# A change to a kernel

A Trainium2 kernel in raw Bass. Each change is traced through the code before it is run; then its result is given, and at the end why.

## The inputs

From the reference program:

~~~python
kernel_name = 'mk_gnn_ffn_d2_gnn_r8_4e29ac'
~~~

The reference program's inputs, by name, type and shape:

~~~text
x: float32 [1250, 512]
src: int32 [41250]
dst: int32 [41250]
edge_weight: float32 [41250]
L0_gnn_W: float32 [512, 512]
L0_ffn_ln1_g: float32 [512]
L0_ffn_ln1_b: float32 [512]
L0_ffn_wq: float32 [512, 512]
L0_ffn_wk: float32 [512, 512]
L0_ffn_wv: float32 [512, 512]
L0_ffn_wo: float32 [512, 512]
L0_ffn_ln2_g: float32 [512]
L0_ffn_ln2_b: float32 [512]
L0_ffn_wr: float32 [512, 64]
L0_ffn_w1: float32 [64, 512, 256]
L0_ffn_b1: float32 [64, 256]
L0_ffn_w2: float32 [64, 256, 512]
L0_ffn_b2: float32 [64, 512]
L1_gnn_W_l: float32 [512, 512]
L1_gnn_b_l: float32 [512]
L1_gnn_W_r: float32 [512, 512]
L1_gnn_gamma: float32 [512]
L1_gnn_beta: float32 [512]
L1_ffn_Wr: float32 [512, 8]
L1_ffn_W1: float32 [8, 512, 256]
L1_ffn_b1: float32 [8, 256]
L1_ffn_W2: float32 [8, 256, 512]
L1_ffn_b2: float32 [8, 512]
~~~

## The kernel

This version passes the check below. Parts that the changes do not touch are left out, as marked.

~~~python
from contextlib import ExitStack
import concourse.bass as bass
from concourse import mybir
F32 = mybir.dt.float32
BF16 = mybir.dt.bfloat16
I16 = mybir.dt.int16
U16 = mybir.dt.uint16
I32 = mybir.dt.int32
U32 = mybir.dt.uint32
ALU = mybir.AluOpType
ACT = mybir.ActivationFunctionType
AX = mybir.AxisListType
N = 1250
D = 512
P = 125
NT = N // P
KD = D // 128
# ... lines 18 to 33 left out
TOP = 2
E0, F0 = 64, 256
WS = 8
EARLY = 5
CAP = 2 * (N * TOP // E0)
E1, F1 = 8, 256
BR = 128
NB = 4 * -(-((N * TOP + E1 * (BR - 1)) // BR) // 4)
FOURS = -(-N * TOP // (4 * BR))
# ... lines 43 to 45 left out
PLACES = NT * 128
# ... lines 47 to 49 left out
class Chain:
    def __init__(self, engine, semaphore, at):
        self.engine, self.semaphore, self.at = engine, semaphore, at
    def __call__(self, instruction):
        self.at[0] += 1
        instruction.then_inc(self.semaphore, 1)
        self.engine.wait_ge(self.semaphore, self.at[0])
# ... lines 57 to 59 left out
    def __call__(self, parts, cols, dtype=F32):
# ... lines 61 to 71 left out
def keep_busy(pe, T, bank, n):
    ones = T.ones_bf[:, 0:128]
    for _ in range(n):
        pe.matmul(T.ps[:, bank, :].rearrange("p (t e) -> p t e", t=4), ones, ones.unsqueeze(1).to_broadcast([P, 4, 128]),
                  start=True, stop=True)
def transpose_group(pe, T, rows, ready, S, use, g, first=0, banks=8):
# ... lines 78 to 88 left out
def copy_group(act, T, out, S, use, g, first=0, banks=8):
# ... lines 90 to 108 left out
def normalize(dve, link, T, out, rows, t, gain=None, shift=None):
# ... lines 110 to 113 left out
    link(dve.scalar_tensor_tensor(out=out[:, t, :], in0=rows[:, t, :], scalar=T.moments[:, t, 0:1], in1=gain,
                                  op0=ALU.subtract, op1=ALU.mult))
# ... lines 116 to 127 left out
        link(dve.scalar_tensor_tensor(out=T.hi_f, in0=T.src_f, scalar=float(k * P), in1=T.hi_f,
                                      op0=ALU.is_ge, op1=ALU.add))
# ... lines 130 to 140 left out
    for a, columns in enumerate((T.lo_col, T.hi_col, T.dst_col, T.w_col)):
# ... lines 142 to 145 left out
    link(dve.scalar_tensor_tensor(out=T.hi_col, in0=T.hi_col, scalar=float(WD), in1=T.dst_col,
                                  op0=ALU.mult, op1=ALU.add))
# ... lines 148 to 150 left out
    for a, rows in enumerate((T.lo_row, T.hi_f, T.dst_f, T.wgt)):
# ... lines 152 to 155 left out
def graph_convolution(nc, T, S, A):
# ... lines 157 to 159 left out
    def visits(engine, name, body, before=None, after=None, peel=True):
# ... lines 161 to 164 left out
        with engine.Fori(0, engine.snap(count, min_val=1, max_val=WINDOWS)) as r:
# ... lines 166 to 177 left out
    def column(columns, g, width):
        return columns[:, bass.ds(g, 1), :].rearrange("e o j -> e (o j)").unsqueeze(2).to_broadcast([EC, CJ, width])
# ... lines 180 to 187 left out
    with nc.Block() as block:
# ... lines 189 to 235 left out
        def _(dve):
# ... lines 237 to 264 left out
            def begin_pass(r):
# ... lines 266 to 269 left out
                dve.scalar_tensor_tensor(out=T.cell_col, in0=T.rel_col, scalar=0.0, in1=T.cell_any,
                                         op0=ALU.is_le, op1=ALU.mult).then_inc(S.pass_step, 1)
# ... lines 272 to 276 left out
            def body(g0, seen, first):
                for i in range(UNROLL):
# ... lines 279 to 284 left out
                    dve.tensor_tensor(T.sources[:, b], lo_iota.unsqueeze(1).to_broadcast([EC, CJ, P]),
                                      column(T.lo_col, g, P), ALU.is_equal).then_inc(S.sources_ready, 1)
# ... lines 287 to 289 left out
                    dve.tensor_tensor(T.cells[:, b], cell_iota.unsqueeze(1).to_broadcast([EC, CJ, WC]),
                                      column(T.cell_col, g, WC), ALU.is_equal).then_inc(S.cells_ready, 1)
            passed = dve.alloc_register("dve_steps")
            def end_pass(seen):
# ... lines 294 to 300 left out
                dve.tensor_scalar(T.base_all, T.base_all, float(WD), None, ALU.add).then_inc(S.pass_step, 1)
# ... lines 302 to 330 left out
        def _(act):
# ... lines 332 to 339 left out
            def turned(i):
# ... lines 341 to 345 left out
            def product_row(t):
                act.wait_ge(S.z_done, t + 1)
                act.activation(T.rows_a[:, t, :], T.ps[:P, t % 2, :], ACT.Copy).then_inc(S.z_copied, 1)
# ... lines 349 to 395 left out
        def _(pe):
            def turn(i):
                pe.wait_ge(S.z_rows, 2 * i + 2)
                for h in range(2):
                    if i > 0:
                        pe.wait_ge(S.tiles_copied, 2 * i + h - 1)
                    for k in (2 * h, 2 * h + 1):
                        for t in (2 * i, 2 * i + 1):
                            c0 = (2 * (k - 2 * h) + t - 2 * i) * P
                            last = pe.transpose(T.ps[:, 2 + h, c0:c0 + P], T.rows_a[:, t, k * 128:(k + 1) * 128],
                                                T.ident[:P, :P])
                    last.then_inc(S.tiles_turned, 1)
# ... lines 408 to 476 left out
def choose(dve, link, T, experts, chosen, gap_ready):
    for t in range(NT):
        last = dve.max(T.top[:, t, :], T.logits[:, t, 0:experts])
    link(last)
    dve.tensor_tensor(T.gap[:], T.top[:, :, 1], T.top[:, :, 0], ALU.subtract).then_inc(gap_ready, 1)
    for t in range(NT):
        last = dve.max_index(T.top_i[:, t, :], T.top[:, t, :], T.logits[:, t, 0:experts])
# ... lines 484 to 487 left out
        last = dve.tensor_tensor(T.onehot[:, j, :, 0:experts], which,
                                 T.expert[:, :, j].unsqueeze(2).to_broadcast([P, NT, experts]), ALU.is_equal)
# ... lines 490 to 527 left out
        last = dve.tensor_tensor(T.place_columns[:, j, :, 1, :], place[:, j, :, 0:columns],
                                 T.tile_iota[:].unsqueeze(2).to_broadcast([P, NT, columns]), ALU.mult)
# ... lines 530 to 541 left out
def make_choices(pe, T, bank, rows, place, columns):
    for t in range(NT):
        last = pe.matmul(T.ps[:rows, bank, 0:columns], T.place_rows[:, t * TOP + 1, :], place[:, 1, t, 0:columns],
                         start=(t == 0), stop=(t == NT - 1))
    return last
# ... lines 547 to 550 left out
def choice_ids(dve, link, T, bank, choice_bank, rows, columns):
    place, low = T.place_ids[:rows, 0:columns], T.ps[:rows, bank, 0:columns]
    link(dve.tensor_scalar(place, low, float(NT), float(NOWHERE), ALU.mult, ALU.add))
    link(dve.tensor_tensor(place, T.ps[:rows, bank, columns:2 * columns], place, ALU.add))
    return dve.scalar_tensor_tensor(out=T.sids[:rows, 0:columns], in0=T.ps[:rows, choice_bank, 0:columns],
                                    scalar=float(PLACES), in1=place, op0=ALU.mult, op1=ALU.add)
# ... lines 557 to 561 left out
def gate_matrices(act, T, t, before, ready):
    if t >= 2:
        act.wait_ge(before, t - 1)
    for j in range(TOP):
        last = act.activation(T.diagonal[:, t % 2, j, :], T.ident[:P, :P], ACT.Copy, scale=T.gate[:, t, j:j + 1])
    last.then_inc(ready, 1)
def gated_sum(pe, T, t, bank, gates_t, biases, rows):
    pe.matmul(T.ps[:P, bank, :], gates_t[:, t * P:(t + 1) * P], biases, start=True, stop=False)
    for j in range(TOP):
        last = pe.matmul(T.ps[:P, bank, :], T.diagonal[:, t % 2, j, :], rows[j][:, t, :], start=False, stop=(j == TOP - 1))
    return last
def projections(nc, T, S, A):
    with nc.Block() as block:
# ... lines 575 to 589 stand in the diff
            for weights, loaded in ((T.w_b, S.wq_loaded), (T.w_a, S.wk_loaded)):
                if j > 0:
                    pe.wait_ge(S.partial_degrees, 1)
                    for c, (c0, n) in enumerate(CHUNKS):
                        last = pe.matmul(T.ps[:, 5 + c, 0:n], T.ones[:P, :], T.rdeg[:P, c0:c0 + n], start=True, stop=True)
                    last.then_inc(S.degrees_done, 1)
                pe.wait_ge(loaded, 16)
# ... lines 597 to 616 left out
        def _(dve):
            link = Chain(dve, S.dve_chain, T.dve_at)
            dve.tensor_reduce(T.rdeg[:P, :], T.ct.rearrange("p k n -> p n k"), AX.X, ALU.add).then_inc(S.partial_degrees, 1)
            dve.wait_ge(S.degrees_done, 1)
            for c, (c0, n) in enumerate(CHUNKS):
                last = dve.tensor_scalar(T.rdeg[:, c0:c0 + n], T.ps[:, 5 + c, 0:n], 1.0, None, ALU.max)
            link(last)
            dve.reciprocal(T.rdeg[:], T.rdeg[:])
            for t in range(NT):
                dve.wait_ge(S.v_done, t + 1)
                dve.tensor_copy(T.v[:, t, :], T.ps[:P, (2 * KD * len(CHUNKS) + t) % 5, :]).then_inc(S.v_copied, 1)
        @block.scalar
        def _(act):
            j = 0
            for out in (T.qt, T.kt):
                for m in range(KD):
                    for c0, n in CHUNKS:
                        act.wait_ge(S.proj_done, j + 1)
                        act.activation(out[:, m, c0:c0 + n], T.ps[:, j % 5, 0:n], ACT.Copy).then_inc(S.proj_copied, 1)
                        j += 1
def attention(nc, T, S, A):
# ... lines 638 to 642 left out
    IN_SCORES = {1: 0, 2: 1, INVERSE: 2}
# ... lines 644 to 656 left out
    spare = [u for u in uses if u[0] not in IN_SCORES]
# ... lines 658 to 664 left out
    def wait_emptied(engine, use):
        if use in act_count:
            engine.wait_ge(S.act_emptied, act_count[use])
        else:
            engine.wait_ge(S.dve_emptied, dve_count[use])
    def wait_filled(engine, use):
        engine.wait_ge(S.bank_filled, place_of[use] + 1)
    with nc.Block() as block:
        @block.sync
        def _(sp):
            sp.dma_start(T.w_b, A.L0_ffn_wo.rearrange("(k p) n -> p k n", k=KD)).then_inc(S.wo_loaded, 16)
        @block.tensor
        def _(pe):
# ... lines 678 to 692 left out
            def turn(n, g):
                for i, (h, t) in enumerate(TURNS_OF[g]):
                    last = pe.transpose(T.ps[:P, bank_of((g, n)), i * P:(i + 1) * P],
                                        T.probs[2 * (n % 2) + h][:, t * P:(t + 1) * P], T.ident[:P, :P])
                last.then_inc(S.bank_filled, 1)
# ... lines 698 to 734 left out
        def empty_turned(engine, copy, n, g, emptied):
            wait_filled(engine, (g, n))
            bank = T.ps[:P, bank_of((g, n)), 0:4 * P]
            if g == 2:
                copy(T.probs_t[:, n % 2, :, 8 * P:N], bank.rearrange("k (h c) -> k h c", h=2)).then_inc(emptied, 1)
# ... lines 740 to 769 left out
        def _(dve):
            link = Chain(dve, S.dve_chain, T.dve_at)
            def first_maximum(n):
# ... lines 773 to 777 left out
                dve.tensor_scalar(T.neg_max[:, slot:slot + 1], T.last_max[:, n % 2:n % 2 + 1], T.row_max[:, slot:slot + 1],
                                  -SCALE, ALU.max, ALU.mult).then_inc(S.max_ready, 1)
# ... lines 780 to 792 left out
            def output(n):
# ... lines 794 to 796 left out
                dve.tensor_tensor(T.ot[:, m, t * P:(t + 1) * P], T.ps[:, bank_of((VALUES, n)), 0:P], T.inverse_t[:, n % 2, :],
                                  ALU.mult).then_inc(S.dve_emptied, 1)
# ... lines 799 to 811 left out
def first_router(nc, T, S, A):
    with nc.Block() as block:
        @block.tensor
        def _(pe):
# ... lines 816 to 848 left out
            make_table(pe, T, 7, CAP, E0).then_inc(S.table_made, 1)
            make_choices(pe, T, 1, CAP, T.onehot, E0).then_inc(S.table_made, 1)
# ... lines 851 to 873 left out
        def _(dve):
# ... lines 875 to 894 left out
            gates(dve, link, T)
            place_tiles(dve, T, T.onehot, E0)
# ... lines 897 to 909 stand in the diff
        @block.sync
        def _(sp):
            for i, v in enumerate((A.L0_ffn_ln2_g, A.L0_ffn_ln2_b)):
                sp.dma_start(T.affine[:, 2 + i, :], v.rearrange("(o d) -> o d", o=1).to_broadcast([P, D]))\
                  .then_inc(S.affine_loaded, 16)
            sp.dma_start(T.w_r, A.L0_ffn_wr.rearrange("(k p) e -> p k e", k=KD)).then_inc(S.wr_loaded, 16)
            for slot in range(EARLY):
                load_expert(sp, T, S, A, slot, slot)
            sp.wait_ge(S.x2_rows, NT)
            for p0, p1 in ((0, 120), (120, P)):
                sp.dma_start(A.rows0.rearrange("(t p) d -> p t d", t=NT)[p0:p1], T.rows_a[p0:p1]).then_inc(S.rows_stored, 16)
            sp.wait_ge(S.rows_stored, 32)
        @block.gpsimd
        def _(pool):
            for t in range(NT):
                pool.wait_ge(S.wo_used, t + 1)
                pool.tensor_tensor(T.x[:, t, :], T.x[:, t, :], T.rows_b[:, t, :], ALU.add)
# ... lines 927 to 952 stand in the diff
    LOOPS = (E0 - PEEL) // WS
    def experts(engine, step):
        for r in range(PEEL):
            step(0, r)
# ... lines 957 to 963 left out
    with nc.Block() as block:
        @block.sync
        def _(sp):
# ... lines 967 to 979 left out
            sp.dma_start(T.b2_rows, A.L0_ffn_b2).then_inc(S.b2_loaded, 16)
            for slot in range(SLOTS):
                sp.wait_ge(S.ey_stored[slot], 16 * E0 // SLOTS)
            for i in range(NT // 2):
                for j, rows in enumerate((T.all_a, T.all_c)):
                    sp.dma_start(rows[:, 2 * i:2 * i + 2],
                                 A.y0[j * PLACES:(j + 1) * PLACES].rearrange("(p t) d -> p t d", t=NT)[:, 2 * i:2 * i + 2])\
                      .then_inc(S.y_gathered[i], 16)
        @block.gpsimd
        def _(pool):
            def gather(e):
                if e >= SLOTS:
                    pool.wait_ge(S.ex_turned, e - SLOTS + 1)
                pool.indirect_dma_start(T.ex[:CAP, e % SLOTS, :], None, A.rows0,
                                        bass.IndirectOffsetOnAxis(ap=T.ids[:CAP, e:e + 1], axis=0),
                                        bounds_check=N - 1, oob_is_err=False).then_inc(S.ex_loaded[e % SLOTS], 16)
            def scatter(e):
                pool.wait_ge(S.ey_copied, e + 1)
                pool.indirect_dma_start(A.y0, bass.IndirectOffsetOnAxis(ap=T.sids[:CAP, e:e + 1], axis=0),
                                        T.ey[:CAP, e % SLOTS, :], None,
                                        bounds_check=TOP * PLACES - 1, oob_is_err=False).then_inc(S.ey_stored[e % SLOTS], 16)
# ... lines 1001 to 1006 left out
        def _(pe):
            def turn(q, r):
                wait_count(pe, S.ex_loaded[r % SLOTS], q, 16 * WS // SLOTS, 16 * (r // SLOTS + 1))
                wait_count(pe, S.ex_turned_copied, q, WS, r - 1)
                for k in range(KD):
                    last = pe.transpose(T.ps[:, r % 2, k * CAP:(k + 1) * CAP], T.ex[:CAP, r % SLOTS, k * 128:(k + 1) * 128],
                                        T.ident[:CAP, :CAP])
                last.then_inc(S.ex_turned, 1)
# ... lines 1015 to 1031 left out
            def step(q, r):
                hidden(q, r)
                if not is_last(q, r):
                    turn(q, r + 1)
                if not isinstance(q, int) or WS * q + r > 0:
                    output(q, r - 1)
# ... lines 1038 to 1041 left out
            pe.transpose(T.ps[:, 6, 0:3 * KD], T.feature_rows, T.ident[:3 * KD, :3 * KD]).then_inc(S.columns_turned, 1)
# ... lines 1043 to 1056 left out
            pe.wait_ge(S.b2_loaded, 16)
            pe.wait_ge(S.wl_copied, 2)
            for t in range(NT):
                if t >= 2:
                    pe.wait_ge(S.bias_added, t - 1)
                pe.matmul(T.ps[:P, 6 + t % 2, :], T.gates_t[:, t * P:(t + 1) * P], T.b2_rows, start=True, stop=True)\
                  .then_inc(S.bias_done, 1)
        @block.scalar
        def _(act):
# ... lines 1066 to 1070 left out
            def step(q, r):
                wait_count(act, S.eh_done, q, WS, r + 1)
                wait_count(act, S.ey_done, q, WS, r - 1)
                for f in range(FK):
                    last = act.activation(T.eh[:, r % 2, f, :], T.ps[:, 2 + r % 2, f * CAP:(f + 1) * CAP],
                                          ACT.Gelu_apprx_tanh, bias=T.eb1[:, f, bass.ds(q * WS + r, 1)])
                last.then_inc(S.eh_ready, 1)
# ... lines 1078 to 1084 left out
        def _(dve):
            def turned(q, r):
# ... lines 1087 to 1090 left out
            def output(q, r):
                wait_count(dve, S.ey_done, q, WS, r + 1)
                wait_count(dve, S.ey_stored[r % SLOTS], q, 16 * WS // SLOTS, 16 * (r // SLOTS))
                dve.tensor_copy(T.ey[:CAP, r % SLOTS, :], T.ps[:CAP, 4 + r % 2, :]).then_inc(S.ey_copied, 1)
            def step(q, r):
                if not is_last(q, r):
                    turned(q, r + 1)
                if not isinstance(q, int) or WS * q + r > 0:
                    output(q, r - 1)
# ... lines 1100 to 1104 left out
            for t in range(NT):
                dve.wait_ge(S.bias_done, t + 1)
                dve.tensor_tensor(T.x[:, t, :], T.ps[:P, 6 + t % 2, :], T.x[:, t, :], ALU.add).then_inc(S.bias_added, 1)
def second_convolution(nc, T, S, A):
    rows = (T.rows_a, T.rows_c)
    with nc.Block() as block:
        @block.tensor
        def _(pe):
            keep_busy(pe, T, 7, 12)
            for t in range(NT):
# ... lines 1115 to 1117 left out
                pe.wait_ge(S.y_gathered[t // 2], 32)
# ... lines 1119 to 1187 left out
        def _(dve):
# ... lines 1189 to 1194 left out
            def normalized(t):
                dve.wait_ge(S.rows_std, 2 * NT + t + 1)
                normalize(dve, link, T, T.rows_a, T.x, t).then_inc(S.conv_rows, 1)
# ... lines 1198 to 1208 left out
            for m in range(KD):
# ... lines 1210 to 1220 left out
                dve.tensor_tensor(shift, T.feature[:, 2, m:m + 1], shift, ALU.subtract).then_inc(S.bn_ready, 1)
# ... lines 1222 to 1224 left out
def second_router(nc, T, S, A):
    with nc.Block() as block:
        @block.sync
        def _(sp):
            sp.dma_start(T.w_r1, A.L1_ffn_Wr.rearrange("(k p) e -> p k e", k=KD)).then_inc(S.wr_loaded, 16)
            sp.dma_start(T.b2_rows1, A.L1_ffn_b2).then_inc(S.b2_loaded, 16)
            sp.dma_start(T.w1, A.L1_ffn_W1.rearrange("e (k p) f -> p e k f", k=KD)).then_inc(S.w12_loaded, 16)
            sp.dma_start(T.w2, A.L1_ffn_W2.rearrange("e (k p) n -> p e k n", k=F1 // 128)).then_inc(S.w12_loaded, 16)
            sp.dma_start(T.b1, A.L1_ffn_b1.rearrange("(o e) f -> o (e f)", o=1).to_broadcast([BR, E1 * F1]))\
              .then_inc(S.b11_loaded, 16)
            sp.wait_ge(S.f_rows, NT)
            sp.dma_start(A.rows1.rearrange("(t p) d -> p t d", t=NT)[0:120], T.rows_b[0:120]).then_inc(S.rows_stored, 16)
            sp.dma_start(A.rows1.rearrange("(t p) d -> p t d", t=NT)[120:P], T.rows_b[120:P]).then_inc(S.rows_stored, 16)
            sp.wait_ge(S.rows_stored, 64)
        @block.tensor
        def _(pe):
# ... lines 1241 to 1252 left out
            for t in range(NT):
                pe.matmul(T.ps[:, 1, 0:E1], T.ones_bf[:, 0:BR], T.onehot[:, TOP, t, 0:E1], start=(t == 0), stop=(t == NT - 1))
            count_before(pe, T, E1).then_inc(S.counted, 1)
            keep_busy(pe, T, 6, 48)
# ... lines 1257 to 1262 stand in the diff
            last.then_inc(S.gates_turned, 1)
        @block.scalar
        def _(act):
# ... lines 1266 to 1282 left out
        def _(dve):
# ... lines 1284 to 1303 left out
            link(dve.tensor_tensor(T.ended[:], T.block_iota[:].unsqueeze(2).to_broadcast([BR, NB, E1]),
                                   T.first_block[:, 1:E1 + 1].unsqueeze(1).to_broadcast([BR, NB, E1]), ALU.is_ge))
            link(dve.tensor_reduce(T.block_expert_f[:], T.ended[:], AX.X, ALU.add))
            dve.tensor_scalar(T.block_expert[:], T.block_expert_f[:], float(E1 - 1), None, ALU.min)
            link(dve.tensor_tensor(T.ended[:, 0:NB // 4, 0], T.block_iota[:].rearrange("p (f b) -> p f b", b=4)[:, :, 0],
# ... lines 1309 to 1315 stand in the diff
                                   choices.unsqueeze(2).to_broadcast([P, NT * TOP, BLOCKS - 1]), ALU.is_le))
            link(dve.tensor_reduce(within[:].rearrange("p t j -> p (t j)"), T.past[:], AX.X, ALU.add))
            link(dve.scalar_tensor_tensor(out=row[:], in0=within[:], scalar=-float(BR), in1=T.position[:],
                                          op0=ALU.mult, op1=ALU.add))
# ... lines 1320 to 1324 left out
            for j in range(TOP):
                last = dve.tensor_tensor(T.place[:, j], T.block_iota[:P].unsqueeze(1).to_broadcast([P, NT, NB]),
                                         within[:, :, j].unsqueeze(2).to_broadcast([P, NT, NB]), ALU.is_equal)
            last.then_inc(S.blocks_placed, 1)
            place_in_rows(dve, T, BR, row, S.placed)
# ... lines 1330 to 1388 stand in the diff
                                     start=(f == 0), stop=(f == FK - 1))
                last.then_inc(S.ry_done, 1)
            def step(q, r, last=False):
                if not is_first(q, r):
                    turn_hidden(q, r - 1)
                hidden(q, r)
                if not last:
# ... lines 1396 to 1494 stand in the diff
    S.const_pool, S.edges_loaded, S.ident_ready = semaphores("const_pool edges_loaded ident_ready")
    S.x_loaded = semaphores(" ".join(f"x_loaded{i}" for i in range(NT // 2)))
    S.starts_ready, S.sums_cleared = semaphores("starts_ready sums_cleared")
    S.wq_loaded, S.affine_loaded = semaphores("wq_loaded affine_loaded")
    S.w0_loaded = semaphores(" ".join(f"w0_loaded{i}" for i in range(2)))
    S.prep_done, S.prep_transposed, S.columns_ready = semaphores("prep_done prep_transposed columns_ready")
    S.dve_chain, S.rows_var, S.rows_std = semaphores("dve_chain rows_var rows_std")
    S.z_rows, S.z_done, S.z_copied = semaphores("z_rows z_done z_copied")
    S.at_added, S.ct_added, S.pass_step = semaphores("at_added ct_added pass_step")
    S.counts_done, S.weighted_ready, S.sources_ready = semaphores("counts_done weighted_ready sources_ready")
    S.products_done, S.cells_ready, S.weights_copied = semaphores("products_done cells_ready weights_copied")
    S.ew_loaded = semaphores(" ".join(f"ew_loaded{i}" for i in range(WS)))
    S.wk_loaded, S.agg_used, S.agg_done = semaphores("wk_loaded agg_used agg_done")
    S.attn_rows, S.xf_var, S.xf_std = semaphores("attn_rows xf_var xf_std")
    S.wv_loaded, S.rows_filled, S.partial_degrees = semaphores("wv_loaded rows_filled partial_degrees")
    S.degrees_done, S.proj_copied, S.proj_done = semaphores("degrees_done proj_copied proj_done")
    S.wo_loaded, S.exp_done, S.scores_done = semaphores("wo_loaded exp_done scores_done")
    S.pads_ready, S.bank_filled, S.act_emptied = semaphores("pads_ready bank_filled act_emptied")
    S.dve_emptied, S.v_copied = semaphores("dve_emptied v_copied")
    S.v_done, S.max_ready, S.inverse_ready = semaphores("v_done max_ready inverse_ready")
    S.wr_loaded, S.wo_used, S.wo_done = semaphores("wr_loaded wo_used wo_done")
    S.x2_rows, S.logits_done, S.chosen = semaphores("x2_rows logits_done chosen")
    S.counted, S.placed, S.table_made = semaphores("counted placed table_made")
    S.gates_ready, S.gates_turned = semaphores("gates_ready gates_turned")
    S.logits_ready, S.gap_ready = semaphores("logits_ready gap_ready")
    S.gap_exp, S.rows_stored = semaphores("gap_exp rows_stored")
    S.columns_loaded, S.ey_done, S.wl_loaded = semaphores("columns_loaded ey_done wl_loaded")
    S.b2_loaded, S.ex_turned = semaphores("b2_loaded ex_turned")
    S.ex_turned_copied, S.eh_ready, S.eh_done = semaphores("ex_turned_copied eh_ready eh_done")
    S.ey_copied, S.columns_turned, S.eb1_ready = semaphores("ey_copied columns_turned eb1_ready")
    S.wl_turned, S.wl_copied, S.moe_added = semaphores("wl_turned wl_copied moe_added")
    S.diagonals_ready, S.moe_done, S.conv_rows = semaphores("diagonals_ready moe_done conv_rows")
    S.ct_ready, S.means_ready, S.sums_done = semaphores("ct_ready means_ready sums_done")
    S.conv_relu, S.conv_done, S.conv_normed = semaphores("conv_relu conv_done conv_normed")
    S.conv_added, S.conv_turned = semaphores("conv_added conv_turned")
    S.bn_var, S.bn_root = semaphores("bn_var bn_root")
    [S.bn_ready] = semaphores("bn_ready")
    S.ex_loaded = semaphores(" ".join(f"ex_loaded{i}" for i in range(4)))
# ... lines 1533 to 1551 stand in the diff
        def sbuf(name, shape, dtype=F32):
            return stack.enter_context(nc.sbuf_tensor("b_" + name, shape, dtype))[:]
        def semaphores(names):
            return [stack.enter_context(nc.semaphore(name)) for name in names.split()]
        S = semaphores_by_name(semaphores)
# ... lines 1557 to 1563 stand in the diff
        T.x = sbuf("x", [P, NT, D])
        T.ident = sbuf("ident", [128, 128])
        T.before = sbuf("before", [P, P], BF16)
        T.ones_bf = sbuf("ones_bf", [P, 128], BF16)
        T.ones = sbuf("ones", [128, 128])
        T.expert_iota = sbuf("expert_iota", [P, E0])
        T.block_iota = sbuf("block_iota", [BR, NB])
        T.row_starts = sbuf("row_starts", [BR, BLOCKS])
        T.part_number = sbuf("part_number", [P, 1])
        T.tile_iota = sbuf("tile_iota", [P, NT])
        T.ids_low = sbuf("ids_low", [128, E0])
        T.ids = sbuf("ids", [128, E0], I32)
        T.ex_ids = sbuf("ex_ids", [128, 4], I32)
        T.stats = sbuf("stats", [P, 6])
        T.moments = sbuf("moments", [P, NT, 2])
        T.spread, T.std, T.rstd, T.gap = (sbuf(n, [P, NT]) for n in ("spread", "std", "rstd", "gap"))
        T.row_max, T.neg_max = (sbuf(n, [P, 4]) for n in ("row_max", "neg_max"))
        T.last_max = sbuf("last_max", [P, 2])
        T.sums2 = sbuf("sums2", [P, 2, 2])
        T.total2 = sbuf("total2", [P, 2, 2])
        T.top = sbuf("top", [P, NT, 8])
# ... lines 1585 to 1591 stand in the diff
        T.bn_std, T.bn_scale, T.bn_shift = (sbuf(n, [128, KD]) for n in ("bn_std", "bn_scale", "bn_shift"))
        T.row_iota = sbuf("row_iota", [P, 128], I16)
        T.lo_iota = T.row_iota[:, 0:P]
        T.w_r1 = sbuf("w_r1", [128, KD, E1])
# ... lines 1596 to 1602 stand in the diff
        affine = sbuf("affine", [P, 4 * D])
        r1, r2, r5, r6 = (sbuf(n, [128, NT * D]) for n in ("r1", "r2", "r5", "r6"))
        AT_END = NT * N + 8
        r34 = sbuf("r34", [128, AT_END + NT * N // 2])
# ... lines 1607 to 1654 left out
        slots = [region[:, i * slot:(i + 1) * slot] for region, n in ((r34, EARLY), (r2, 2), (r6, WS - EARLY - 2))
# ... lines 1656 to 1688 left out
        table(cut, BR, NB)
        T.place = cut(P, TOP * NT * NB, BF16).rearrange("p (j t b) -> p j t b", j=TOP, t=NT)
        cut = Carve(r6, E1 * F1)
# ... lines 1692 to 1707 stand in the diff
         "L1_ffn_b1", "L1_ffn_W2", "L1_ffn_b2"]
def by_name(places, out):
# ... lines 1710 to 1729 left out
~~~

## The check

Each version is built for the chip and then run in the instruction-level simulator with its race detector on. The run must end, and the outputs must be finite and agree with the reference within bounds. A version can fail by a data race, a semaphore race, a deadlock, NaN or inf, wrong values, a read of memory that it has not written, or a refusal by the build. The simulator fills memory that was never written with NaN and refuses most reads of bytes that still belong to an earlier tile.

## Change 1, to the kernel above

~~~diff
--- before.py
+++ after.py
@@ -575,15 +575,16 @@
         @block.sync
         def _(sp):
             sp.dma_start(T.w_v, A.L0_ffn_wv.rearrange("(k p) n -> p k n", k=KD)).then_inc(S.wv_loaded, 16)
-            spare = NB - 4 * FOURS
-            sp.dma_start(A.y1[4 * FOURS:NB].rearrange("b r d -> r b d"),
-                         T.feats.rearrange("p k n -> p (k n)")[:, 0:spare * D].rearrange("p (b d) -> p b d", b=spare))\
-              .then_inc(S.rows_filled, 16)
+            feats = T.feats.rearrange("p k n -> p (k n)")
+            for j in range(TOP):
+                spare = A.y1[j * PLACES + NT * P:(j + 1) * PLACES].rearrange("(p t) d -> p (t d)", t=NT)
+                for c0, c1 in ((0, KD * N), (KD * N, NT * D)):
+                    sp.dma_start(spare[:, c0:c1], feats[0:128 - P, 0:c1 - c0]).then_inc(S.rows_filled, 16)
             for j in range(TOP):
                 filled = A.y0[j * PLACES:(j + 1) * PLACES].rearrange("(p t) d -> p (t d)", t=NT)
                 for c0, c1 in ((0, KD * N), (KD * N, NT * D)):
-                    sp.dma_start(filled[:, c0:c1], T.feats.rearrange("p k n -> p (k n)")[:, 0:c1 - c0]).then_inc(S.rows_filled, 16)
-            sp.wait_ge(S.rows_filled, 80)
+                    sp.dma_start(filled[:, c0:c1], feats[:, 0:c1 - c0]).then_inc(S.rows_filled, 16)
+            sp.wait_ge(S.rows_filled, 128)
         @block.tensor
         def _(pe):
             j = 0
@@ -897,13 +898,9 @@
             dve.wait_ge(S.counted, 1)
             positions(dve, link, T, E0)
             place_in_rows(dve, T, CAP, T.position, S.placed)
-            keep, row = T.keep, T.scratch
+            keep = T.keep
             link(dve.tensor_scalar(keep[:], T.position[:], float(CAP), None, ALU.is_lt))
             link(dve.tensor_tensor(T.gate[:], T.gate[:], keep[:], ALU.mult))
-            link(dve.tensor_scalar(row[:], T.position[:], float(CAP - 1), None, ALU.min))
-            link(dve.scalar_tensor_tensor(out=row[:], in0=T.expert[:], scalar=float(CAP), in1=row[:],
-                                          op0=ALU.mult, op1=ALU.add))
-            dve.tensor_copy(T.row_i[:], row[:])
             gate_rows(dve, link, T, E0, S.gates_ready)
             dve.wait_ge(S.table_made, 1)
             token_ids(dve, link, T, 7, CAP, E0)
@@ -927,26 +924,6 @@
 def wait_count(engine, semaphore, q, per, n):
     if not isinstance(q, int) or per * q + n > 0:
         engine.wait_ge(semaphore, q * per + n)
-def gather_rows(pool, T, rows, slots, parts, loops, ids_ready, turned, loaded):
-    def column(q, r):
-        pool.tensor_copy(T.ex_ids[:parts, r % 4:r % 4 + 1], T.ids[:parts, bass.ds(q * 4 + r, 1)]).then_inc(ids_ready, 1)
-    def gather(q, r, last=False):
-        wait_count(pool, turned, q, 4, r - 1)
-        pool.wait_ge(ids_ready, q * 4 + (r + 1))
-        if not last:
-            column(q, r + 1)
-        pool.indirect_dma_start(slots[:parts, r % 2, :], None, rows,
-                                bass.IndirectOffsetOnAxis(ap=T.ex_ids[:parts, r % 4:r % 4 + 1], axis=0),
-                                bounds_check=N - 1, oob_is_err=False)\
-            .then_inc(loaded[r % 2], 16)
-    column(0, 0)
-    for r in range(4):
-        gather(0, r)
-    with pool.Fori(0, loops) as q:
-        for r in range(4, 8):
-            gather(q, r)
-    for r in range(4, 8):
-        gather(loops, r, isinstance(loops, int) and r == 7)
 def first_experts(nc, T, S, A):
     FK = F0 // 128
     PEEL, SLOTS, LAG = 4, 4, 6
@@ -1257,6 +1234,7 @@
             pe.wait_ge(S.partitions_placed, 2 * TOP)
             pe.wait_ge(S.placed, 3)
             make_table(pe, T, 7, BR, NB).then_inc(S.table_made, 1)
+            make_choices(pe, T, 3, BR, T.place, NB).then_inc(S.table_made, 1)
             pe.wait_ge(S.gates_ready, 2)
             for t in range(NT):
                 last = pe.transpose(T.ps[:E1, 4 + t // 4, t % 4 * P:(t % 4 + 1) * P], T.gate_rows[:, t, 0:E1], T.ident[:P, :P])
@@ -1309,7 +1287,6 @@
                                    T.first_block[:, E1:E1 + 1].to_broadcast([BR, NB // 4]), ALU.is_lt))
             link(dve.tensor_reduce(T.totals[:, 0:1], T.ended[:, 0:NB // 4, 0], AX.X, ALU.add))
             dve.tensor_scalar(T.loops[0:1, 0:1], T.totals[0:1, 0:1], 2.0, None, ALU.subtract)
-            dve.tensor_scalar(T.loops[0:1, 1:2], T.totals[0:1, 0:1], 2.0, 2.0, ALU.mult, ALU.subtract)
             within, row, at = T.keep, T.scratch, T.begin
             choices = T.position[:].rearrange("p t j -> p (t j)")
             link(dve.tensor_tensor(T.past[:], T.row_starts[:P, 1:].unsqueeze(1).to_broadcast([P, NT * TOP, BLOCKS - 1]),
@@ -1330,59 +1307,103 @@
             dve.wait_ge(S.blocks_placed, 1)
             place_tiles(dve, T, T.place, NB).then_inc(S.placed, 1)
             dve.wait_ge(S.placed, 3)
-            link(dve.scalar_tensor_tensor(out=row[:], in0=within[:], scalar=float(BR), in1=row[:], op0=ALU.mult, op1=ALU.add))
-            dve.tensor_copy(T.row_i[:], row[:])
             gate_rows(dve, link, T, E1, S.gates_ready)
             dve.wait_ge(S.table_made, 3)
             token_ids(dve, link, T, 7, BR, NB)
 def second_experts(nc, T, S, A):
     FK = F1 // 128
+    SLOTS = 4
+    def loops_of(engine):
+        return engine.value_load(T.loops[0:1, 0:1], min_val=FOURS - 2, max_val=NB // 4 - 2)
     def blocks(engine, step):
-        pairs = engine.value_load(T.loops[0:1, 1:2], min_val=2 * FOURS - 2, max_val=NB // 2 - 2)
-        for r in range(2):
+        loops = loops_of(engine)
+        for r in range(4):
             step(0, r)
-        with engine.Fori(0, pairs) as q:
-            for r in range(2, 4):
+        with engine.Fori(0, loops) as q:
+            for r in range(4, 8):
                 step(q, r)
-        step(pairs, 2)
-        step(pairs, 3, last=True)
-        return pairs, 3
+        for r in range(4, 8):
+            step(loops, r, last=(r == 7))
+        return loops, 7
     def is_first(q, r):
-        return isinstance(q, int) and 2 * q + r == 0
+        return isinstance(q, int) and 4 * q + r == 0
     def expert_of(engine, q, r):
-        return engine.value_load(T.block_expert[0:1, bass.ds(q * 2 + r, 1)], min_val=0, max_val=E1 - 1)
+        return engine.value_load(T.block_expert[0:1, bass.ds(q * 4 + r, 1)], min_val=0, max_val=E1 - 1)
     with nc.Block() as block:
         @block.gpsimd
         def _(pool):
-            loops = pool.value_load(T.loops[0:1, 0:1], min_val=FOURS - 2, max_val=NB // 4 - 2)
-            gather_rows(pool, T, A.rows1, T.rx, BR, loops, S.rx_ids_ready, S.rx_turned, S.rx_loaded)
+            def columns(q, r):
+                pool.tensor_copy(T.ex_ids[:, r % 4:r % 4 + 1], T.ids[:, bass.ds(q * 4 + r, 1)]).then_inc(S.rx_ids_ready, 1)
+                pool.tensor_copy(T.ey_ids[:, r % 4:r % 4 + 1], T.sids[:, bass.ds(q * 4 + (r - 4 if r >= 4 else r), 1)])\
+                    .then_inc(S.rx_ids_ready, 1)
+            def gather(q, r):
+                pool.indirect_dma_start(T.rx[:, r % 4, :], None, A.rows1,
+                                        bass.IndirectOffsetOnAxis(ap=T.ex_ids[:, r % 4:r % 4 + 1], axis=0),
+                                        bounds_check=N - 1, oob_is_err=False).then_inc(S.rx_loaded[r % 4], 16)
+            def scatter(q, r, stored):
+                pool.wait_ge(S.ry_copied, q * 4 + (r - 3))
+                pool.indirect_dma_start(A.y1, bass.IndirectOffsetOnAxis(ap=T.ey_ids[:, r % 4:r % 4 + 1], axis=0),
+                                        T.ry[:, r % 4, :], None, bounds_check=last_place, oob_is_err=False)\
+                    .then_inc(stored, 16)
+            def turn(q, r):
+                wait_count(pool, S.rx_turned, q, 4, r - 3)
+                pool.wait_ge(S.rx_ids_ready, q * 8 + 2 * (r + 1))
+                columns(q, r + 1)
+                gather(q, r)
+                if not isinstance(q, int) or r >= 4:
+                    scatter(q, r, S.ry_stored[r % 4])
+            last_place = pool.alloc_register("last_place")
+            pool.reg_mov(last_place, TOP * PLACES - 1)
+            pool.wait_ge(S.places_ready, 1)
+            columns(0, 0)
+            loops = loops_of(pool)
+            for r in range(4):
+                turn(0, r)
+            with pool.Fori(0, loops) as q:
+                for r in range(4, 8):
+                    turn(q, r)
+            for r in range(4, 8):
+                turn(loops, r)
+            for r in range(8, 12):
+                pool.wait_ge(S.rx_ids_ready, loops * 8 + 2 * (r + 1))
+                if r < 11:
+                    columns(loops, r + 1)
+                scatter(loops, r, S.ry_last)
+        @block.sync
+        def _(sp):
+            sp.wait_ge(S.ry_last, 64)
+            for i in range(NT // 2):
+                for j, rows in enumerate((T.all_a, T.all_d)):
+                    sp.dma_start(rows[:, 2 * i:2 * i + 2],
+                                 A.y1[j * PLACES:(j + 1) * PLACES].rearrange("(p t) d -> p t d", t=NT)[:, 2 * i:2 * i + 2])\
+                      .then_inc(S.y_gathered[i], 16)
         @block.tensor
         def _(pe):
             def turn(q, r):
-                wait_count(pe, S.rx_loaded[r % 2], q, 16, 16 * (r // 2 + 1))
-                wait_count(pe, S.rx_copied, q, 2, r - 1)
+                wait_count(pe, S.rx_loaded[r % SLOTS], q, 16, 16 * (r // SLOTS + 1))
+                wait_count(pe, S.rx_copied, q, 4, r - 1)
                 for k in range(KD):
-                    last = pe.transpose(T.ps[:, r % 2, k * BR:(k + 1) * BR], T.rx[:, r % 2, k * 128:(k + 1) * 128], T.ident[:])
+                    last = pe.transpose(T.ps[:, r % 2, k * BR:(k + 1) * BR], T.rx[:, r % SLOTS, k * 128:(k + 1) * 128], T.ident[:])
                 last.then_inc(S.rx_turned, 1)
             def hidden(q, r):
                 e = expert_of(pe, q, r)
-                wait_count(pe, S.rx_copied, q, 2, r + 1)
-                wait_count(pe, S.rh_summed, q, 2, r - 1)
+                wait_count(pe, S.rx_copied, q, 4, r + 1)
+                wait_count(pe, S.rh_summed, q, 4, r - 1)
                 for k in range(KD):
                     last = pe.matmul(T.ps[:, 2 + r % 2, 0:F1], T.rx_t[:, r % 2, k, :],
                                      T.w1[:, bass.ds(e, 1), k, :].rearrange("p o f -> p (o f)"),
                                      start=(k == 0), stop=(k == KD - 1))
                 last.then_inc(S.rh_done, 1)
             def turn_hidden(q, r):
-                wait_count(pe, S.rh_ready, q, 2, r + 1)
-                wait_count(pe, S.rh_copied, q, 2, r - 1)
+                wait_count(pe, S.rh_ready, q, 4, r + 1)
+                wait_count(pe, S.rh_copied, q, 4, r - 1)
                 for f in range(FK):
                     last = pe.transpose(T.ps[:, 4 + r % 2, f * BR:(f + 1) * BR], T.rh[:, r % 2, f * 128:(f + 1) * 128], T.ident[:])
                 last.then_inc(S.rh_turned, 1)
             def output(q, r):
                 e = expert_of(pe, q, r)
-                wait_count(pe, S.rh_copied, q, 2, r + 1)
-                wait_count(pe, S.ry_copied, q, 2, r - 1)
+                wait_count(pe, S.rh_copied, q, 4, r + 1)
+                wait_count(pe, S.ry_copied, q, 4, r - 1)
                 for f in range(FK):
                     last = pe.matmul(T.ps[:, 6 + r % 2, :], T.rh_t[:, r % 2, f, :],
                                      T.w2[:, bass.ds(e, 1), f, :].rearrange("p o n -> p (o n)"),
@@ -1396,99 +1417,81 @@
                     turn(q, r + 1)
                 if not is_first(q, r):
                     output(q, r - 1)
-            keep_busy(pe, T, 7, 26)
+            keep_busy(pe, T, 1, 26)
             pe.wait_ge(S.w12_loaded, 32)
             turn(0, 0)
             end = blocks(pe, step)
             turn_hidden(*end)
             output(*end)
+            pe.wait_ge(S.b2_loaded, 32)
+            for t in range(NT):
+                if t >= 2:
+                    pe.wait_ge(S.bias_added, NT + t - 1)
+                pe.matmul(T.ps[:P, t % 2, :], T.gates_t1[:, t * P:(t + 1) * P], T.b2_rows1, start=True, stop=True)\
+                  .then_inc(S.bias_done, 1)
         @block.scalar
         def _(act):
             def hidden(q, r):
-                wait_count(act, S.rh_summed, q, 2, r + 1)
-                wait_count(act, S.rh_turned, q, 2, r - 1)
+                wait_count(act, S.rh_summed, q, 4, r + 1)
+                wait_count(act, S.rh_turned, q, 4, r - 1)
                 act.activation(T.rh[:, r % 2, :], T.rh_sum[:, r % 2, :], ACT.Gelu).then_inc(S.rh_ready, 1)
             def turned(q, r):
-                wait_count(act, S.rh_turned, q, 2, r + 1)
-                wait_count(act, S.ry_done, q, 2, r - 1)
+                wait_count(act, S.rh_turned, q, 4, r + 1)
+                wait_count(act, S.ry_done, q, 4, r - 1)
                 act.activation(T.rh_t[:, r % 2], T.ps[:, 4 + r % 2, 0:F1].rearrange("p (f c) -> p f c", f=FK), ACT.Copy)\
                    .then_inc(S.rh_copied, 1)
-            def store(q, r, stored):
-                wait_count(act, S.ry_copied, q, 2, r + 1)
-                act.dma_start(A.y1[bass.ds(q * 2 + r, 1)].rearrange("o c d -> (o c) d"), T.ry[:, r % 2, :])\
-                   .then_inc(stored, 16)
             def step(q, r, last=False):
                 if not is_first(q, r):
                     turned(q, r - 1)
                 hidden(q, r)
-                if not is_first(q, r):
-                    store(q, r - 1, S.ry_last if last else S.ry_stored[(r - 1) % 2])
             act.preload_act_table(ACT.Gelu)
             end = blocks(act, step)
             turned(*end)
-            store(*end, S.ry_last)
-            act.wait_ge(S.ry_last, 32)
+            out = A.out.rearrange("(t p) d -> p t d", t=NT)
+            for i in range(NT // 2):
+                act.wait_ge(S.out_ready, 2 * i + 2)
+                for p0, p1 in ((0, 120), (120, P)):
+                    act.dma_start(out[p0:p1, 2 * i:2 * i + 2], T.x[p0:p1, 2 * i:2 * i + 2]).then_inc(S.out_stored, 16)
+            act.wait_ge(S.out_stored, 16 * NT)
         @block.vector
         def _(dve):
             def turned(q, r):
-                wait_count(dve, S.rx_turned, q, 2, r + 1)
-                wait_count(dve, S.rh_done, q, 2, r - 1)
+                wait_count(dve, S.rx_turned, q, 4, r + 1)
+                wait_count(dve, S.rh_done, q, 4, r - 1)
                 dve.tensor_copy(T.rx_t[:, r % 2], T.ps[:, r % 2, :].rearrange("p (k c) -> p k c", k=KD)).then_inc(S.rx_copied, 1)
             def hidden(q, r):
                 e = expert_of(dve, q, r)
-                wait_count(dve, S.rh_done, q, 2, r + 1)
-                wait_count(dve, S.rh_ready, q, 2, r - 1)
+                wait_count(dve, S.rh_done, q, 4, r + 1)
+                wait_count(dve, S.rh_ready, q, 4, r - 1)
                 dve.tensor_tensor(T.rh_sum[:, r % 2, :], T.ps[:, 2 + r % 2, 0:F1],
                                   T.b1_of[:, bass.ds(e, 1), :].rearrange("p o f -> p (o f)"), ALU.add).then_inc(S.rh_summed, 1)
             def output(q, r):
-                wait_count(dve, S.ry_done, q, 2, r + 1)
-                wait_count(dve, S.ry_stored[r % 2], q, 16, 16 * (r // 2))
-                dve.tensor_copy(T.ry[:, r % 2, :], T.ps[:, 6 + r % 2, :]).then_inc(S.ry_copied, 1)
+                wait_count(dve, S.ry_done, q, 4, r + 1)
+                wait_count(dve, S.ry_stored[r % SLOTS], q, 16, 16 * (r // SLOTS))
+                dve.tensor_copy(T.ry[:, r % SLOTS, :], T.ps[:, 6 + r % 2, :]).then_inc(S.ry_copied, 1)
             def step(q, r, last=False):
                 hidden(q, r)
                 if not last:
                     turned(q, r + 1)
                 if not is_first(q, r):
                     output(q, r - 1)
+            link = Chain(dve, S.dve_chain, T.dve_at)
+            choice_ids(dve, link, T, 7, 3, BR, NB).then_inc(S.places_ready, 1)
             dve.wait_ge(S.b11_loaded, 16)
             turned(0, 0)
             end = blocks(dve, step)
             output(*end)
-def finish(nc, T, S, A):
-    rows = (T.rows_a, T.rows_d)
-    with nc.Block() as block:
-        @block.gpsimd
-        def _(pool):
-            for t in range(NT):
-                for j in range(TOP):
-                    pool.indirect_dma_start(rows[j][:, t, :], None, A.y1.rearrange("b c d -> (b c) d"),
-                                            bass.IndirectOffsetOnAxis(ap=T.row_i[:, t, j:j + 1], axis=0))\
-                        .then_inc(S.y1_gathered[t // 2], 16)
-        @block.scalar
-        def _(act):
-            for t in range(NT):
-                gate_matrices(act, T, t, S.moe1_done, S.diagonals1_ready)
-        @block.tensor
-        def _(pe):
-            pe.wait_ge(S.b2_loaded, 32)
-            for t in range(NT):
-                if t >= 8:
-                    pe.wait_ge(S.out_ready, t - 7)
-                pe.wait_ge(S.diagonals1_ready, t + 1)
-                pe.wait_ge(S.y1_gathered[t // 2], 64)
-                gated_sum(pe, T, t, t % 8, T.gates_t1, T.b2_rows1, rows).then_inc(S.moe1_done, 1)
-        @block.vector
-        def _(dve):
-            for t in range(NT):
-                dve.wait_ge(S.moe1_done, t + 1)
-                dve.tensor_tensor(T.x[:, t, :], T.ps[:P, t % 8, :], T.x[:, t, :], ALU.add).then_inc(S.out_ready, 1)
-        @block.sync
-        def _(sp):
-            for t in range(NT):
-                sp.wait_ge(S.out_ready, t + 1)
-                for p0, p1 in ((0, 120), (120, P)):
-                    sp.dma_start(A.out[t * P + p0:t * P + p1], T.x[p0:p1, t, :]).then_inc(S.out_stored, 16)
-            sp.wait_ge(S.out_stored, 32 * NT)
+            for t in range(NT):
+                dve.wait_ge(S.bias_done, NT + t + 1)
+                dve.tensor_tensor(T.x[:, t, :], T.ps[:P, t % 2, :], T.x[:, t, :], ALU.add).then_inc(S.bias_added, 1)
+            dve.wait_ge(S.bias_added, 2 * NT)
+            rows = (T.rows_a, T.rows_d)
+            for t in range(NT):
+                dve.wait_ge(S.y_gathered[t // 2], 64)
+                link(dve.scalar_tensor_tensor(out=T.x[:, t, :], in0=rows[0][:, t, :], scalar=T.gate[:, t, 0:1],
+                                              in1=T.x[:, t, :], op0=ALU.mult, op1=ALU.add))
+                dve.scalar_tensor_tensor(out=T.x[:, t, :], in0=rows[1][:, t, :], scalar=T.gate[:, t, 1:2],
+                                         in1=T.x[:, t, :], op0=ALU.mult, op1=ALU.add).then_inc(S.out_ready, 1)
 def semaphores_by_name(semaphores):
     S = Named()
     S.tiles_copied, S.tiles_turned = semaphores("tiles_copied tiles_turned")
@@ -1533,19 +1536,18 @@
     S.ey_stored = semaphores(" ".join(f"ey_stored{i}" for i in range(4)))
     S.bias_done, S.bias_added = semaphores("bias_done bias_added")
     S.y_gathered = semaphores(" ".join(f"y_gathered{i}" for i in range(NT // 2)))
-    S.y1_gathered = semaphores(" ".join(f"y1_gathered{i}" for i in range(NT // 2)))
     [S.w12_loaded] = semaphores("w12_loaded")
     S.b11_loaded, S.f_rows = semaphores("b11_loaded f_rows")
     S.rx_ids_ready, S.rx_turned = semaphores("rx_ids_ready rx_turned")
     S.rx_copied, S.rh_summed, S.rh_done = semaphores("rx_copied rh_summed rh_done")
     S.rh_ready, S.rh_copied, S.rh_turned = semaphores("rh_ready rh_copied rh_turned")
     S.ry_copied, S.ry_done, S.ry_last = semaphores("ry_copied ry_done ry_last")
-    S.moe1_done, S.diagonals1_ready, S.out_ready = semaphores("moe1_done diagonals1_ready out_ready")
+    S.places_ready, S.out_ready = semaphores("places_ready out_ready")
     [S.out_stored] = semaphores("out_stored")
     [S.ones_bf_ready] = semaphores("ones_bf_ready")
     S.partitions_placed, S.blocks_placed = semaphores("partitions_placed blocks_placed")
-    S.rx_loaded = semaphores(" ".join(f"rx_loaded{i}" for i in range(2)))
-    S.ry_stored = semaphores(" ".join(f"ry_stored{i}" for i in range(2)))
+    S.rx_loaded = semaphores(" ".join(f"rx_loaded{i}" for i in range(4)))
+    S.ry_stored = semaphores(" ".join(f"ry_stored{i}" for i in range(4)))
     return S
 def program(nc, A):
     with ExitStack() as stack:
@@ -1557,7 +1559,7 @@
         A.rows0 = nc.dram_tensor("rows0", [N, D], F32).ap()
         A.y0 = nc.dram_tensor("y0", [TOP * PLACES, D], F32).ap()
         A.rows1 = nc.dram_tensor("rows1", [N, D], F32).ap()
-        A.y1 = nc.dram_tensor("y1", [NB, BR, D], F32).ap()
+        A.y1 = nc.dram_tensor("y1", [TOP * PLACES, D], F32).ap()
         T = Named()
         T.dve_at = [0]
         T.ps = stack.enter_context(nc.psum_tensor("ps", [128, 8, 512], F32))
@@ -1585,7 +1587,6 @@
         T.top_i = sbuf("top_i", [P, NT, 8], U32)
         T.expert, T.gate, T.position, T.keep, T.begin, T.scratch = (
             sbuf(n, [P, NT, TOP]) for n in ("expert", "gate", "position", "keep", "begin", "scratch"))
-        T.row_i = sbuf("row_i", [P, NT, TOP], I32)
         T.feature = sbuf("feature", [128, 3, KD])
         T.bn_parts = sbuf("bn_parts", [128, KD, 3, 6])
         T.bn_moments = sbuf("bn_moments", [128, KD, 2])
@@ -1596,7 +1597,7 @@
         T.totals = sbuf("totals", [BR, E1])
         T.first_block = sbuf("first_block", [BR, E1 + 1])
         T.block_expert_f = sbuf("block_expert_f", [BR, NB])
-        T.loops = sbuf("loops", [1, 2], I32)
+        T.loops = sbuf("loops", [1, 1], I32)
         T.block_expert = sbuf("block_expert", [BR, NB], I32)
         T.rdeg = sbuf("rdeg", [128, N])
         w_a, w_b = (sbuf(n, [128, KD, D]) for n in ("w_a", "w_b"))
@@ -1692,16 +1693,16 @@
         T.below = cut(BR, E1 * BLOCKS).rearrange("p (e k) -> p e k", e=E1)
         T.ended = cut(BR, NB * E1).rearrange("p (b e) -> p b e", b=NB)
         T.past = cut(P, NT * TOP * (BLOCKS - 1)).rearrange("p (c k) -> p c k", c=NT * TOP)
+        T.sids, T.place_ids, T.ey_ids = cut(BR, NB, I32), cut(BR, NB), cut(BR, 4, I32)
         second_router(nc, T, S, A)
         T.b1_of = T.b1.rearrange("p (e f) -> p e f", e=E1)
         cut = Carve(r1)
-        T.rx = cut(128, 2 * D).rearrange("p (s d) -> p s d", s=2)
+        T.rx = cut(128, 4 * D).rearrange("p (s d) -> p s d", s=4)
         T.rx_t = cut(128, 2 * KD * BR).rearrange("p (s k c) -> p s k c", s=2, k=KD)
         T.rh_sum, T.rh = (cut(128, 2 * F1).rearrange("p (s f) -> p s f", s=2) for _ in range(2))
         T.rh_t = cut(128, 2 * F1).rearrange("p (s f c) -> p s f c", s=2, f=F1 // 128)
-        T.ry = cut(128, 2 * D).rearrange("p (s d) -> p s d", s=2)
+        T.ry = r5[:, 0:4 * D].rearrange("p (s d) -> p s d", s=4)
         second_experts(nc, T, S, A)
-        finish(nc, T, S, A)
 NAMES = ["x", "src", "dst", "edge_weight", "L0_gnn_W", "L0_ffn_ln1_g", "L0_ffn_ln1_b", "L0_ffn_wq", "L0_ffn_wk",
          "L0_ffn_wv", "L0_ffn_wo", "L0_ffn_ln2_g", "L0_ffn_ln2_b", "L0_ffn_wr", "L0_ffn_w1", "L0_ffn_b1", "L0_ffn_w2",
          "L0_ffn_b2", "L1_gnn_W_l", "L1_gnn_b_l", "L1_gnn_W_r", "L1_gnn_gamma", "L1_gnn_beta", "L1_ffn_Wr", "L1_ffn_W1",
~~~

### Trace

1. The hunks in order.
   - projections: `spare` rows of y1 filled from feats; `rows_filled` wait 80 → 128.
   - first_router: `row_i` arithmetic removed. `gather_rows` removed.
   - second_router: `make_choices` into bank 3, another `table_made`; `loops[0,1]` and `row_i` removed.
   - second_experts: loop of four, rx and ry with 4 slots, gathers and scatters on pool with `ex_ids`/`ey_ids`, sync loads `all_a`/`all_d`, bias matmuls in banks 0 and 1, gated sum on DVE, output DMAs on ACT, `keep_busy` bank 7 → 1. `finish` removed.
   - Semaphores: `places_ready` new, `y1_gathered`, `moe1_done`, `diagonals1_ready` gone; `rx_loaded`, `ry_stored` become 4.
   - Memory: y1 is [2560, 512]; `sids`, `place_ids`, `ey_ids` cut from r6; rx in r1; ry in r5.

2. Fill. PLACES = 1280, so `j * PLACES + NT * P` leaves 30 rows, viewed as 3 partitions × 5120. The pieces are 5000 and 120 columns, and `feats[0:128 - P, ...]` has 3 partitions × 5000. Eight DMAs give 8 × 16 = 128, the number waited for. The other 1250 rows per choice must come from scatters; layer 1 has blocks for every choice rather than a capacity, so all are written.

3. Choices. `make_choices(pe, T, 3, BR, T.place, NB)` reads `place[:, 1, t, 0:28]` and `place_rows`, after `placed, 3` and `partitions_placed`. DVE reaches its last `placed` only after `blocks_placed`. The bank holds 28 columns, and the gate transposes use 4, 5, 6. Earlier users of bank 3 may stand in lines 1241 to 1252, which are left out.

4. Does `choice_ids` need `table_made` 4? DVE waits for 3 only, and that covers the table. The choices are read in the next Block. The earlier code likewise relied on the Block boundary: DVE wrote `T.ids` last and pool read it in the next Block with no semaphore. In addition `gates_turned` comes from a later PE instruction, and matmuls complete in program order, as the Trainium skill's TensorE page states.

5. Banks at the start of second_experts. DVE reads banks 7 and 3 in `choice_ids`. `keep_busy` now writes bank 1, turn(0,0) bank 0, hidden(0,0) bank 2. Bank 3 is first written by hidden(0,1), after `rx_copied` ≥ 2, increments DVE makes after `choice_ids`; bank 7 follows later. Each DVE instruction there takes one PSUM input. No collision results.

6. Gather trips. columns(0,0) gives `rx_ids_ready` 2; turn(0,0) waits 2, issues columns(0,1), gathers into slot 0. Turn 4 waits `rx_turned` ≥ 1, so block 0 has left rx slot 0. Its ey slot holds sids column 0, set by columns(0,4), and the scatter waits `ry_copied` ≥ 1. With loops = 4, turn(4,7) waits 32 + 16 = 48 and calls columns(4,8), ids column 24. The tail r = 8 waits 32 + 18 = 50, equal to 25 column pairs × 2. The last scatter takes sids column 16 + 7 = 23 and `ry_copied` ≥ 24: all 24 blocks.

7. Bounds at loops = 5: ids column up to 31 of 64, sids column 27 of 28. Ids columns 28 to 31 are beyond what `token_ids` writes for NB; the first router wrote 64 columns on CAP = 78 partitions. The old `gather(loops, 7, ...)` had `last` false for a register, so it too read column 4·loops + 8 on 128 partitions. The fetched values are never used, but only the initialisation in left-out lines would settle partitions 78 to 127 should loops reach 5. It stays a small risk.

8. Are id slots rewritten under a live DMA? columns(q, r+1) writes `ex_ids` slot (r-3) % 4, while `rx_turned` ≥ r-3 proves only block r-4 turned; gather r-3 may still be moving data. For `ey_ids` the scatter of turn r-3 may also be moving. The Trainium skill's DMA page says SWDGE descriptors are computed on the GpSimd cores, so the ids are consumed at descriptor generation rather than by the transfer. Pool also waits on `rx_ids_ready` for copies issued after gather r-3 before this rewrite. The skill warns that consecutive Pool instructions are no barrier between cores; the intervening completed copies are what separates them. A detector that holds the id read open until DMA completion would call this a race. It is the weakest point found.

9. Ry slots. DVE output of block b waits `ry_stored[b % 4]` ≥ 16·(b // 4), so scatter b-4 is complete. Scatter b-4 is issued in turn b, which needs `rx_turned` b-3 and `ry_copied` b-3, both earlier work. No cycle forms. Each `ry_stored` and `rx_loaded` semaphore has one DMA in flight; `ry_last` takes four DMAs and is waited at the full 64.

10. Y1 loads. `ry_last` 64 implies the last four scatters have landed, and DVE's outputs of those blocks had waited for all earlier ones. By then rx, rh_t, b1, sids and ey_ids have been consumed, so overlap of `all_a`/`all_d` with r1, r5 or r6 is ordered. `T.all_d` is bound in left-out lines, as `all_a` and `all_c` are.

11. Space: r1 takes 2048 + 1024 + 512 + 512 + 512 = 4608 of 5120 floats. Ry takes 2048 of r5; whether `gates_t1` or `b2_rows1` stands there is in left-out lines. In r6 the new cuts add 60 words after `past`.

12. Tail. `bias_done` and `bias_added` start at NT = 10, and the waits use NT + t + 1 and NT + t - 1, so banks 0 and 1 alternate safely. Their last expert readers preceded `rx_copied`, which PE awaited. `b2_loaded` 32 and `y_gathered` 64 are 16 + 16 and 32 + 32. DVE waits `bias_added` 2·NT, then `link` separates the two updates of x. The sum is x + bias + gates × rows, the former `gated_sum` result. `out_stored` is 5 × 2 × 16 = 160 = 16·NT.

13. The removed finish waits have replacements: the row data through `y_gathered`, x through `bias_added` and `out_ready`. `last_place` as a register bound is new; nothing printed forbids it.

14. No certain fault appears. The riskiest access is the id-slot rewrite of step 8, closed by `pool.wait_ge(S.rx_ids_ready, q * 8 + 2 * (r + 1))` together with descriptor generation on Pool; if it does not close, a data race would come first. The forecast is a pass, with moderate confidence.

Verdict before the run: it passes the check (chance of passing: 64 in 100).

### Result

The version failed with a data race.

~~~text
RaceCondition: Single-core race (core 0)
WRITE(b_ex_ids) without proper synchronization with prior op READ(b_ex_ids) that updates rx_loaded0 to 16, but this WRITE only waited on rx_loaded0 >= 0.
Prior Instruction I-10009 :  PL DMACopy out=[dt.float32@b_r1_set:[[5120, 128], [1, 512]]] in=[dt.float32@rows1_set:[[512, 1250], [1, 512]], dt.int32@b_ex_ids_set:[[4, 128], [1, 1]], R[Pool_val_1249_10007]] queue=qPoolDynamic mode=Copy oob_is_err=False cce_op=AluOpType.bypass single_packet=False ant_dge_precooked=False  update:S[rx_loaded0]+=16
Current Instruction I-10023 :  PL TensorCopy wait:S[rx_ids_ready]>=8 out=[dt.int32@b_ex_ids_set:[[4, 128], [1, 1]]] in=[dt.int32@b_ids_set+4:[[64, 128], [1, 1]]]  update:S[rx_ids_ready]++1
~~~

## Trying a fix

Step 8 found this: gather 0 (I-10009) reads `ex_ids` slot 0 and raises `rx_loaded0` to 16, while `columns(0, 4)` (I-10023) waits only `rx_ids_ready` >= 8. The `ey_ids` copy needs its slot's previous scatter landed, counted on `ry_stored`.

~~~diff
--- before.py
+++ after.py
@@ -1334,4 +1334,6 @@
         def _(pool):
             def columns(q, r):
+                wait_count(pool, S.rx_loaded[r % 4], q, 16, 16 * (r // 4))
+                wait_count(pool, S.ry_stored[r % 4], q, 16, 16 * (r // 4 - 1))
                 pool.tensor_copy(T.ex_ids[:, r % 4:r % 4 + 1], T.ids[:, bass.ds(q * 4 + r, 1)]).then_inc(S.rx_ids_ready, 1)
                 pool.tensor_copy(T.ey_ids[:, r % 4:r % 4 + 1], T.sids[:, bass.ds(q * 4 + (r - 4 if r >= 4 else r), 1)])\
~~~

Column c now waits for gather c - 4 at 16 * (c // 4) and for the scatter of turn c - 4 at 16 less. Both DMAs were issued one turn before or earlier, so no cycle forms, and each semaphore's next increment follows the wait. In the tail, c = 9 to 11 asks for 16 * loops + 32 and + 16, which the gathers and scatters do reach. What remains is mostly risk hidden in left-out memory placements. Chance of passing: 83 in 100.

The patched version passed the check.

The pass confirms the `rx_loaded` wait for the reported pair. The `ry_stored` wait rests on the same reasoning; no run tested either alone, and the patched version was not run on a chip. This cures the fault with completion waits. It also adds an order: `columns(q, r + 1)` stands before `gather(q, r)`, so `gather(q, r)` now also waits for gather r-3 and for the scatter of turn r-3. The printed code shows no further place to mend.

## Why change 1 failed

The deciding rule comes from the message: the check counts an indirect DMA's read of its ids as open until the DMA's completion. Before the change, `wait_count(pool, turned, q, 4, r - 1)` in `gather_rows` stood before the column copy and covered it, because PE turns a block only after its gather has landed.

Harm on a chip is unclear. The Trainium skill's DMA page has GpSimd cores build SWDGE descriptors, which suggests that the ids were already consumed, but proves no moment for that read.

The trace in hindsight. Step 8 had the right pair and count, then closed it wrongly. It let descriptor generation and the later copies' `rx_ids_ready` stand for the gather's completion. Those increments belong to the copies; the gather's own is `.then_inc(S.rx_loaded[r % 4], 16)`. Step 14 repeated that closing and based its forecast of a pass on it.

Going to four `rx` slots relaxed the wait on turned blocks from r-1 to r-3. That suffices for the `rx` slot, where gather r reuses the slot of block r-4, but it is one short for the ids column, which is copied one block ahead.

Step 8's worry about `ey_ids` was also sound: Pool did not wait on `ry_stored` before it rewrote the column of the scatter issued in turn r-3. That is likely a second race, though no run reported it.

To carry over. When a change deepens a buffer ring and relaxes its wait, recount that wait for every other ring it guarded, and under this checker require, before an id column is rewritten, something that proves the completion of the indirect DMA that read it, such as a wait on its own semaphore, or on one raised only after that completion, as the old wait on `turned` was.
